# A change to a kernel

A Trainium2 kernel in raw Bass. Each change is traced through the code before it is run; then its result is given, and at the end why.

## The kernel

This version passes the check below. Parts that the changes do not touch are left out, as marked.

~~~python
import numpy as np
import concourse.bass as bass
from concourse import mybir
from contextlib import ExitStack
F32 = mybir.dt.float32
BF16 = mybir.dt.bfloat16
I32 = mybir.dt.int32
ALU = mybir.AluOpType
ACT = mybir.ActivationFunctionType
AX = mybir.AxisListType
P = 128
D = 256
DE = 64
F = D + DE
GT = 1664
G = 8
RG = 8
OG = 4
# ... lines 19 to 24 stand in the diff
EPS = 1e-6
def sizes(n_nodes, n_edges):
    nb = -(-n_nodes // P)
    per_load = max(k for k in range(1, 8) if nb % k == 0)
    return nb, (per_load, -(-n_edges // P)), -(-n_edges // (P * GT)) * GT
def build(nc, x, src, dst, edges, w_message, w_mlp, feature_params, row_params, out, NB, XB, T):
    NG = T // G
    RT = RG * G
    ROUNDS = NG // RG
# ... lines 34 to 47 stand in the diff
    h_table = nc.dram_tensor("h_table", (NB * P, D), F32, kind="Internal").ap()
    dump = nc.dram_tensor("dump", (P, D), F32, kind="Internal").ap()
    x_blocks = x.rearrange("(b p) d -> p b d", p=P)
    h_blocks = h_table.rearrange("(b p) d -> p b d", p=P)
    x_rows = x.rearrange("(p b) d -> p b d", p=P)
    h_rows = h_table.rearrange("(p b) d -> p b d", p=P)
    out_blocks = out.rearrange("(b p) d -> p b d", p=P)
    ctx = ExitStack()
    with ctx:
# ... lines 57 to 60 left out
        def sem(name):
            return ctx.enter_context(nc.semaphore(name))
        steer = sb("steer", [1, NG, W], I32)
        ring = sb("ring", [P, RT, F])
        ring_flat = ring[:, :, :].rearrange("p t f -> p (t f)")
        E_, D_, C_, B_, A_ = range(LAG)
        def in_ring(first, n):
            return [ring[:, first + k, 0:D] for k in range(n)]
# ... lines 69 to 71 left out
        w_end, scaled_end, o_end = in_ring(20, LAG), in_ring(25, LAG), in_ring(30, LAG)
        ST_end = ring_flat[:, 36 * F:36 * F + 3 * P].rearrange("p (c n) -> p c n", n=P)
        few = ring_flat[:, 40 * F:40 * F + 140].rearrange("p (j k) -> p j k", k=20)
        stats_end, mv_end = few[:, :, 0:6], few[:, :, 6:8]
        var_end, std_end, ry_end, rt_end, ru_end, rstd_end = (few[:, :, 8 + k] for k in range(6))
        onehot = sb("onehot", [P, OG * G, P])
        close_hot = sb("close_hot", [P, P])
        src_all = sb("src_all", [P, NG, G], I32)
        dst_f = sb("dst_f", [P, T])
        dst_rel = sb("dst_rel", [P, T + AHEAD * G])
# ... lines 82 to 88 stand in the diff
        last_i = flat[:, T:2 * T].bitcast(I32)
        below = dst_rel[:, 0:T]
        visit_rows = sb("visit_rows", [P, 7, D])
        rel = visit_rows[:, :, :].rearrange("p j f -> p (j f)")[:, 0:T]
        zero_w = sb("zero_w", [P, P], BF16)
        zero_row = sb("zero_row", [P, F], BF16)
        iota_i = sb("iota_i", [P, P], I32)
        iota = sb("iota", [P, P])
        lane_i = sb("lane_i", [P, 1], I32)
        lane = sb("lane", [P, 1])
        block_start_i = sb("block_start_i", [P, NB], I32)
        block_start = sb("block_start", [P, NB])
        parity_i = sb("parity_i", [1, NB], I32)
# ... lines 102 to 104 left out
        visit_sel = sb("visit_sel", [1, NB], I32)
        whole_f = sb("whole_f", [1, 4])
        whole = sb("whole", [1, 4], I32)
        spans = sb("spans", [P, NG])
        widest = sb("widest", [P, 1])
        highest = sb("highest", [P, 1])
        wrong = sb("wrong", [P, 2])
# ... lines 112 to 115 left out
        ok_i = sb("ok_i", [P, 1], I32)
        opened_ok = sb("opened_ok", [1, NG])
        blk_sum = sb("blk_sum", [1, NG])
        at_f = sb("at_f", [1, NG])
        at_g = sb("at_g", [1, NG])
# ... lines 121 to 130 left out
        wm = sb("wm", [P, 3, D])
        wl = sb("wl", [P, 3, 2, D])
        fp = sb("fp", [P, 4, 2])
        rows = sb("rows", [P, 3 * D])
        b2_row = rows[:, 2 * D:3 * D]
        S_cur = sb("S_cur", [P, F])
        ST = sb("ST", [P, 3, P])
        h_in = sb("h_in", [P, D])
# ... lines 139 to 142 left out
        z = sb("z", [P, D])
# ... lines 144 to 149 left out
        o = sb("o", [P, D])
# ... lines 151 to 162 left out
        agg = agg_bank[:, 0:D]
        back = agg_bank[:, D:2 * D]
        zT = z_bank[:, 0:D]
        n_wrong_at = y_bank[:, D:D + 2]
        y = [z_bank[:, D:2 * D], y_bank[:, 0:D]]
        r = [r_bank[:, k * D:(k + 1) * D] for k in range(2)]
        agg_end = {B_: r_bank[:, 0:D], A_: acc_banks[:, 0, 0:D]}
        zT_end = {B_: acc_banks[:, 1, 0:D], A_: st_bank[:, 0:D]}
        y0_end = {B_: acc_banks[:, 1, D:2 * D], A_: st_bank[:, D:2 * D]}
        y1_end = {C_: y_bank[:, 0:D], B_: z_bank[:, D:2 * D], A_: acc_banks[:, 0, 0:D]}
# ... lines 173 to 180 stand in the diff
        raw_src_in = sem("raw_src_in")
        params_in = sem("params_in")
        iotas = sem("iotas")
        setup_step = sem("setup_step")
        lasts_ready = sem("lasts_ready")
        blocks_ready = sem("blocks_ready")
        dst_ready = sem("dst_ready")
        rel_ready = sem("rel_ready")
        wrong_ready = sem("wrong_ready")
        wrong_counted = sem("wrong_counted")
        x_stats_ready = sem("x_stats_ready")
        x_moments_ready = sem("x_moments_ready")
        x_std_ready = sem("x_std_ready")
        x_step = sem("x_step")
        x_norm_ready = sem("x_norm_ready")
        h_ready = sem("h_ready")
        w2_ready = sem("w2_ready")
# ... lines 198 to 209 stand in the diff
        h_in_in = sem("h_in_in")
        late_in = sem("late_in")
        block_closed = sem("block_closed")
        block_saved = sem("block_saved")
        st_done = sem("st_done")
        ST_ready = sem("ST_ready")
        agg_ready = sem("agg_ready")
        back_ready = sem("back_ready")
        moments_ready = sem("moments_ready")
# ... lines 219 to 230 left out
        end_rows_in = sem("end_rows_in")
# ... lines 232 to 249 left out
        engines = ExitStack()
        block = engines.enter_context(nc.Block())
        steer_flat = steer[:, :, :].rearrange("a g n -> a (g n)")
        def registers(eng, n):
            return [eng.alloc_register(f"number{i}_of_{n}") for i in range(n)]
        def numbers(eng, regs, table, start, *tops):
            eng.load(regs, table[0:1, bass.ds(start, len(regs))])
            return [eng.snap(r, min_val=0, max_val=tops[min(k, len(tops) - 1)]) for k, r in enumerate(regs)]
        def floored(eng, to, n):
            eng.reg_alu(to, n, 0, ALU.max)
            return eng.snap(to, min_val=0, max_val=NB - 1)
# ... lines 261 to 305 stand in the diff
                    at = numbers(nc.sync, row_regs, rows_flat, i * P + c * BY_ROW, NB * P - 1)
                    for q in range(BY_ROW):
# ... lines 308 to 326 stand in the diff
                sp.dma_start(out_blocks[:, NB - LAG + b, :], o_end[b]).then_inc(end_stored, 16)
            sp.wait_ge(out_stored, 16 * (NB + 1))
        @block.gpsimd
        def _(pool):
            nc.gpsimd.iota(iota_i[:, :], pattern=[[1, P]], base=0, channel_multiplier=0)
# ... lines 332 to 364 stand in the diff
        def open_acc(at):
            return nc.tensor.matmul(acc_of(at), zero_w[:, :], zero_row[:, :], start=True, stop=True, skip_group_check=True)
        def layer_matmuls(layer, u, to):
            for c in range(2):
                for k in range(2):
                    mm = nc.tensor.matmul(to[:, c * P:(c + 1) * P], wl[:, layer, k, c * P:(c + 1) * P],
                                          u[:, k * P:(k + 1) * P], start=(k == 0), stop=(k == 1))
            return mm
        def transposed(z, to):
# ... lines 374 to 376 left out
        def aggregated(ST, to):
            for c in range(3):
                m = min(P, F - c * P)
                mm = nc.tensor.matmul(to, ST[0:m, c, :], wm[0:m, c, :], start=(c == 0), stop=(c == 2))
            return mm
        def last_layer(u, to):
            for k in range(2):
                mm = nc.tensor.matmul(to, u[:, k * P:(k + 1) * P], wl[:, 2, k, :], start=(k == 0), stop=(k == 1))
            return mm
        def sums_transposed():
            for c in range(3):
                m = min(P, F - c * P)
                t = nc.tensor.transpose(st_bank[0:m, c * P:(c + 1) * P], S_cur[:, c * P:c * P + m], ident[:, :])
            return t
        def pe_visit(pe, n, sel, close):
# ... lines 392 to 402 left out
            open_acc(sel)
# ... lines 404 to 438 left out
        @block.tensor
        def _(pe):
            pe.wait_ge(wrong_ready, 2)
            nc.tensor.matmul(n_wrong_at, ones[:, :], wrong[:, :], start=True, stop=True).then_inc(wrong_counted, 1)
            pe.wait_ge(tables, 1)
            whole_regs = registers(nc.tensor, 3)
            visit_reg, tail_reg = nc.tensor.alloc_register("visit"), nc.tensor.alloc_register("tail")
            passes, tail, tail_sel = numbers(nc.tensor, whole_regs, whole, 0, NB)
            tail = floored(nc.tensor, tail_reg, whole_regs[1])
# ... lines 448 to 499 stand in the diff
                tile(tiles - 1).then_inc(group_free, 1)
            def close_pass():
                nc.tensor.matmul(acc_of(nc.s_assert_within(tail_sel, 0, 1)), zero_w[:, :], zero_row[:, :], start=False,
                                 stop=True, skip_group_check=True).then_inc(block_closed, 1)
            def end_pass(p):
# ... lines 505 to 515 stand in the diff
                with nc.tensor.Fori(1, passes) as p:
                    end_pass(p - 1)
                    with nc.tensor.Fori(0, ROUNDS) as i:
                        for k in range(RG):
                            group(p, i, k, "later")
                pe_end(pe, close_pass)
        def normalised_T(zT, uT):
            for c in range(2):
                op = nc.scalar.activation(uT[:, c * P:(c + 1) * P], zT[:, c * P:(c + 1) * P], ACT.Identity,
                                          scale=fp[:, 2, c:c + 1], bias=fp[:, 3, c:c + 1])
            return op
        def relu_of(layer, y, r):
            for c in range(2):
                op = nc.scalar.activation(r[:, c * P:(c + 1) * P], y[:, c * P:(c + 1) * P], ACT.Relu,
                                          bias=fp[:, layer, c:c + 1])
            return op
        def sums_copied(ST):
            nc.scalar.activation(ST[:, 0:2, :].rearrange("p c n -> p (c n)"), st_bank[:, 0:2 * P], ACT.Copy)
            return nc.scalar.activation(ST[0:DE, 2, :], st_bank[0:DE, 2 * P:3 * P], ACT.Copy)
        def act_visit(act, n, sel, load_at, late_at, store):
            act.wait_ge(moments_ready, n + 1)
            nc.scalar.activation(std[:, :], mv[:, :, 1], ACT.Sqrt, bias=eps[:, 0:1]).then_inc(std_ready, 1)
            act.dma_start(h_in[:, :], h_blocks[:, bass.ds(load_at, 1), :].rearrange("p b d -> p (b d)")).then_inc(h_in_in, 16)
            act.dma_start(h_late[:, :], h_blocks[:, bass.ds(late_at, 1), :].rearrange("p b d -> p (b d)")).then_inc(late_in, 16)
            act.dma_start(x_late[:, :], x_blocks[:, bass.ds(late_at, 1), :].rearrange("p b d -> p (b d)")).then_inc(late_in, 16)
# ... lines 541 to 543 left out
            nc.scalar.activation(S_cur[:, :], acc_of(sel), ACT.Copy).then_inc(block_saved, 1)
# ... lines 545 to 551 left out
        def act_end(act, sel, store):
            def roots(count, first, n):
                act.wait_ge(end_moments, count)
                nc.scalar.activation(std_end[:, first:first + n], mv_end[:, first:first + n, 1], ACT.Sqrt,
                                     bias=eps[:, 0:1]).then_inc(end_std, 1)
            act.wait_ge(moments_ready, NB)
            nc.scalar.activation(std[:, :], mv[:, :, 1], ACT.Sqrt, bias=eps[:, 0:1]).then_inc(std_ready, 1)
            act.wait_ge(block_closed, NB)
            nc.scalar.activation(S_cur[:, :], acc_of(sel), ACT.Copy).then_inc(block_saved, 1)
# ... lines 561 to 586 left out
        @block.scalar
        def _(act):
            nc.scalar.preload_act_table(ACT.Sqrt)
            def x_root(u):
                wide = XB if UNITS[u][0] == "chunk" else G
                act.wait_ge(x_moments_ready, u + 1)
                nc.scalar.activation(x_std[:, u % 2, 0:wide], x_mv[:, u % 2, 0:wide, 1], ACT.Sqrt,
                                     bias=x_eps[:, 0:1]).then_inc(x_std_ready, 1)
            def x_to_h(u):
# ... lines 596 to 630 stand in the diff
            for n in range(LAG):
                sel = numbers(nc.scalar, sel_reg, visit_sel, n, 1)[0]
                act_visit(act, n, sel, max(n - 1, 0), max(n - 4, 0), dump)
            with nc.scalar.Fori(LAG, NB - 1) as n:
                sel = numbers(nc.scalar, sel_reg, visit_sel, n, 1)[0]
                act_visit(act, n, sel, n - 1, n - 4, row(n - LAG))
            sel = numbers(nc.scalar, sel_reg, visit_sel, NB - 1, 1)[0]
            act_end(act, sel, row(NB - 1 - LAG))
        def dve_visit(dve, n, close=None):
            def stepped(k):
                steps = nc.vector.compute_val(n * STEPS + k)
# ... lines 642 to 684 left out
        def dve_end(dve):
# ... lines 686 to 690 left out
            def need(count):
                dve.wait_ge(end_step, count)
# ... lines 693 to 696 left out
            def roots(count, first, n, between=()):
                js = slice(first, first + n)
                dve.wait_ge(end_moments, count)
                step(nc.vector.tensor_scalar(var_end[:, js], mv_end[:, js, 1], EPS, None, ALU.add))
                dve.wait_ge(end_std, count)
                inverse_at = step(nc.vector.reciprocal(ry_end[:, js], std_end[:, js]))
                for j, b in between:
                    scale(j, b)
# ... lines 705 to 711 left out
            def scale(j, b):
                return step(nc.vector.scalar_tensor_tensor(scaled_end[b], w_end[b], mv_end[:, j, 0:1], out_scale,
                                                           ALU.subtract, ALU.mult))
            def finish(j, b):
                nc.vector.scalar_tensor_tensor(o_end[b], scaled_end[b], rstd_end[:, j:j + 1], x_end[:, b, :],
                                               ALU.mult, ALU.add).then_inc(end_out, 1)
            def residual(j, b):
                dve.wait_ge(end_agg, 1 if b == B_ else 2)
                op = nc.vector.scalar_tensor_tensor(v_end[b], agg_end[b], 0.0, h_end[:, b, :], ALU.max, ALU.add)
# ... lines 721 to 743 left out
            scaled_at = scale(1, E_)
# ... lines 745 to 757 left out
            scaled_at = scale(3, D_)
# ... lines 759 to 773 left out
            scale(4, C_)
# ... lines 775 to 778 left out
        def _(dve):
# ... lines 780 to 785 left out
            nc.vector.memset(highest[:, :], -float(P - 1))
            nc.vector.memset(eps[:, :], EPS)
            nc.vector.memset(blk[:, 0:1], 0.0)
            nc.vector.memset(ones[:, :], 1.0)
            nc.vector.memset(zero_w[:, :], 0.0).then_inc(group_free, RG)
# ... lines 791 to 799 left out
            def x_scale(u, k):
                s, wide = u % 2, slice(0, XB if UNITS[u][0] == "chunk" else G)
# ... lines 802 to 806 left out
                elif k == 1:
                    dve.wait_ge(x_step, u * 4 + 1)
                    nc.vector.tensor_tensor(x_t[:, wide], x_y[:, wide], x_var[:, wide], ALU.mult).then_inc(x_step, 1)
                elif k == 2:
                    dve.wait_ge(x_step, u * 4 + 2)
                    nc.vector.scalar_tensor_tensor(x_u[:, wide], x_t[:, wide], -0.5, x_y[:, wide], ALU.mult, ALU.mult).then_inc(x_step, 1)
                elif k == 3:
# ... lines 814 to 816 left out
                elif k == 4:
                    dve.wait_ge(x_step, u * 4 + 4)
                    nc.vector.scalar_tensor_tensor(x_shift[:, s, wide], x_mv[:, s, wide, 0], -1.0, x_rstd[:, s, wide],
                                                   ALU.mult, ALU.mult).then_inc(x_norm_ready, 1)
            def x_aggregate(u):
                dve.wait_ge(x_stats_ready, u + 1)
                if u >= 2:
                    dve.wait_ge(x_norm_ready, u - 1)
                for k in range(XB if UNITS[u][0] == "chunk" else G):
                    op = nc.vector.bn_aggr(x_mv[:, u % 2, k, :], x_stats[:, u % 2, k, :])
                op.then_inc(x_moments_ready, 1)
            def x_moments(u):
# ... lines 829 to 842 stand in the diff
                    if u >= 1 and k == 0:
                        x_aggregate(u - 1)
                    if k >= 2 and left:
                        x_scale(u - 1, left.pop(0))
                for k in left:
                    x_scale(u - 1, k)
            def x_finish():
                x_aggregate(len(UNITS) - 1)
                for k in range(5):
                    x_scale(len(UNITS) - 1, k)
            def cast_iotas():
# ... lines 854 to 860 left out
            def shift_lasts():
                dve.wait_ge(last_in, 16)
                nc.vector.tensor_scalar(last_i[:, :], last_i[:, :], P.bit_length() - 1, None, ALU.arith_shift_right).then_inc(lasts_ready, 1)
            def check_keys():
                dve.wait_ge(blocks_ready, 1)
                dve.wait_ge(dst_ready, 1)
                nc.vector.scalar_tensor_tensor(rel[:, :], blk[:, 1:T + 1], -float(P), dst_f[:, :], ALU.mult, ALU.add)
                nc.vector.scalar_tensor_tensor(below[:, :], blk[:, 0:T], -float(P), dst_f[:, :], ALU.mult, ALU.add).then_inc(rel_ready, 1)
                step(nc.vector.tensor_tensor(spans[:, :], blk[:, G:T + 1:G], blk[:, 0:T:G], ALU.subtract))
                step(nc.vector.tensor_reduce(widest[:, :], spans[:, :], AX.X, ALU.max))
                nc.vector.tensor_scalar(narrow[:, :], widest[:, :], 1.0, None, ALU.is_le)
            def relative_keys():
# ... lines 873 to 877 left out
                step(nc.vector.scalar_tensor_tensor(dst_rel[:, 0:T], blk[:, 1:T + 1], per_block[:, 0:1], dst_f[:, :], ALU.mult, ALU.add))
                nc.vector.tensor_scalar(dst_rel[:, T:T + AHEAD * G], dst_rel[:, 0:AHEAD * G], -float(P), None, ALU.add).then_inc(keys_ready, 1)
            by_group = blk[0:1, 1:T + 1].rearrange("a (g q) -> a g q", q=G)
            opened = blk[0:1, 0:T:G]
            def column(at):
                return at.rearrange("a (g q) -> a g q", q=1)
            def closing_places():
# ... lines 885 to 889 left out
            def steering():
                nc.vector.tensor_scalar(steer[:, :, 0:G], last_i[0:1, :].rearrange("a (g q) -> a g q", q=G), 1, ok_i[0:1, 0:1], ALU.bitwise_and, ALU.bitwise_and)
                nc.vector.tensor_scalar(steer[:, :, AT:AT + 1], column(at_g[:, :]), ok[0:1, 0:1], 0.0, ALU.mult, ALU.max)
                nc.vector.tensor_scalar(steer[:, :, VSEL:VSEL + 1], steer[:, :, VISIT:VISIT + 1], 1, None, ALU.bitwise_and)
                nc.vector.scalar_tensor_tensor(steer[:, :, CLOSES:CLOSES + 1], column(blk[0:1, G:T + 1:G]), ok[0:1, 0:1],
# ... lines 895 to 900 left out
                nc.vector.tensor_copy(whole[:, :], whole_f[:, :]).then_inc(tables, 1)
            def second_layer():
                dve.wait_ge(params_in, PARAMS)
                for k in range(2):
                    op = nc.vector.tensor_tensor(wl[:, 2, k, k * P:(k + 1) * P], wl[:, 2, k, k * P:(k + 1) * P], ident[:, :], ALU.add)
                op.then_inc(w2_ready, 1)
            def first_onehots(a):
                dve.wait_ge(keys_ready, 1)
# ... lines 909 to 929 stand in the diff
            visit_reg, tail_reg = nc.vector.alloc_register("visit"), nc.vector.alloc_register("tail")
            passes, tail = numbers(nc.vector, whole_regs, whole, 0, NB)
            tail = floored(nc.vector, tail_reg, whole_regs[1])
            regs = registers(nc.vector, W - AT)
            def group(p, i, k):
                g = i * RG + k
                at, _, closes, _ = numbers(nc.vector, regs, steer_flat, g * W + AT, G - 1, 1, T)
                visit = floored(nc.vector, visit_reg, regs[VISIT - AT])
                def close():
                    nc.vector.tensor_scalar(close_hot[:, :], iota[:, :],
                                            block_start[:, bass.ds(visit, 1)],
                                            dst_f[:, bass.ds(g * G + at, 1)],
                                            ALU.add, ALU.is_equal).then_inc(close_ready, 1)
                with nc.vector.If(closes > 0):
                    dve_visit(dve, visit, close)
                    nc.vector.nop()
                dve.wait_ge(group_free, p * NG + g + 1 + AHEAD + RG - OG)
                for j in range(G):
                    op = nc.vector.tensor_scalar(onehot[:, ((k + AHEAD) % OG) * G + j, :], iota[:, :],
                                                 dst_rel[:, bass.ds((g + AHEAD) * G + j, 1)], None, ALU.is_equal)
                op.then_inc(onehots, 1)
            with nc.Fori(0, ROUNDS, engines=[mybir.EngineType.DVE], hint_back_edge=True) as i:
                for k in range(RG):
                    group(0, i, k)
            dve.wait_ge(end_rows_in, 32)
            for b in range(LAG):
                nc.vector.tensor_tensor(hb_end[:, b, :], h_end[:, b, :], b2_row, ALU.add)
                op = nc.vector.tensor_tensor(x_end[:, b, :], x_end[:, b, :], rows[:, D:2 * D], ALU.add)
            op.then_inc(end_rows_ready, 1)
            dve_visit(dve, nc.s_assert_within(tail + 0, 0, NB - 1))
            with nc.vector.If(passes < 2):
                dve_end(dve)
            with nc.vector.Else():
                with nc.vector.Fori(1, passes) as p:
                    ends = nc.vector.compute_val(p * NG + AHEAD)
# ... lines 965 to 967 left out
                    keys = nc.vector.compute_val(p + 1)
                    dve.wait_ge(tables, 1)
                    dve.wait_ge(keys_ready, keys)
                    with nc.Fori(0, ROUNDS, engines=[mybir.EngineType.DVE], hint_back_edge=True) as i:
                        for k in range(RG):
                            group(p, i, k)
                    dve_visit(dve, nc.s_assert_within(p + tail, 0, NB - 1))
                dve_end(dve)
        engines.close()
        nc.sync.wait_ge(end_stored, 16 * LAG)
def kernel(**inputs):
# ... lines 979 to 982 left out
    n_nodes, n_edges = a["x"].shape[0], a["src"].shape[0]
    NB, XB, T = sizes(n_nodes, n_edges)
    NG = T // GT
    x = np.zeros((NB * P, D), a["x"].dtype)
    x[:n_nodes] = a["x"]
    src = np.zeros(T * P, a["src"].dtype)
    src[:n_edges] = a["src"]
    dst = np.full(T * P, NB * P - 1, a["dst"].dtype)
    dst[:n_edges] = a["dst"]
    edges = np.zeros((T * P, DE), a["edge_attr_64"].dtype)
    edges[:n_edges] = a["edge_attr_64"]
    wrap = list(range(NG)) + [0]
    src, edges = src.reshape(NG, GT, P), edges.reshape(NG, GT, P, DE)
    by_feature = np.stack([a[L + n] for n in ("mlp_b0", "mlp_b1", "ln_aggr_scale", "ln_aggr_bias")])
    arrays = {
        "x": x,
        "src": np.ascontiguousarray(src[wrap].transpose(0, 2, 1)),
        "dst": np.ascontiguousarray(dst.reshape(T, P).T),
        "edges": np.ascontiguousarray(edges[wrap].transpose(0, 2, 1, 3)),
        "w_message": np.ascontiguousarray(a[L + "W_message"]),
        "w_mlp": np.concatenate([a[L + f"mlp_W{i}"] for i in range(3)]),
        "feature_params": np.ascontiguousarray(by_feature.reshape(4, 2, P).transpose(2, 0, 1)),
        "row_params": np.concatenate([a[L + "ln_out_scale"], a[L + "ln_out_bias"], a[L + "mlp_b2"]]),
    }
    nc = bacc.Bacc("TRN2", target_bir_lowering=False, num_devices=1)
    args = {n: nc.dram_tensor(n, v.shape, mybir.dt.from_np(v.dtype), kind="ExternalInput").ap() for n, v in arrays.items()}
    out = nc.dram_tensor("out", (NB * P, D), F32, kind="ExternalOutput").ap()
    build(nc, **args, out=out, NB=NB, XB=XB, T=T)
    got = run_bass_kernel_spmd(nc, [arrays], core_ids=[0])
    return got.results[0]["out"][:n_nodes]
~~~

## The check

Each version is built for the chip and then run in the instruction-level simulator with its race detector on. The run must end, and the outputs must be finite and agree with the reference within bounds. A version can fail by a data race, a semaphore race, a deadlock, NaN or inf, wrong values, a read of memory that it has not written, or a refusal by the build. The simulator fills memory that was never written with NaN and refuses most reads of bytes that still belong to an earlier tile. The race detector takes semaphore waits and drains, with what follows from them, as order. Queue order serves between TensorE's matmuls and transposes, except in the row-tile case below; on another engine it does not order a compute instruction's write after an earlier compute instruction's read, whatever the distance. It also counts as data races, when nothing orders them, two engines on one PSUM bank and 32-partition quadrant, reads included; two matmuls from different row tiles of one tiling mode into one bank and quadrant; and two Pool instructions in which different Q7 cores both read or both write the same 16 partitions, the cores being counted from each operand's start partition. A wait on an engine's compute instruction covers its earlier compute instructions. Most reads of SBUF or PSUM bytes last written under another tensor's name are refused, padding included.

## Change 1, to the kernel above

~~~diff
--- before.py
+++ after.py
@@ -19,6 +19,9 @@
 PT = 2
 BY_ROW = 32
 XS = 5
+IN_RING = 4
+AT_ONCE = 6
+EG = 0
 AHEAD = 2
 LAG = 5
 EPS_IN = 1e-5
@@ -34,14 +37,22 @@
     XB, real = XB
     ENDS = min(max(real - (NG - 1) * G, 1), G)
     NX = NB // XB
+    RAWS = RG + EG
+    MID = (NG - RAWS - 1) // RG
+    TAIL = NG - RAWS - MID * RG
+    LATE = RG - TAIL
     UNITS = []
     for n in range(NX):
         UNITS.append(("chunk", n))
-        if n < NX - 1 and (NX - n) % 2 == 0 and NX - n <= 6:
+        if n >= NX - 9 and n != NX - 2:
             UNITS.append(("raw", sum(kind == "raw" for kind, _ in UNITS)))
-    UNITS += [("raw", k) for k in range(sum(kind == "raw" for kind, _ in UNITS), RG)]
-    EARLY = UNITS.index(("raw", 1))
+    UNITS += [("raw", k) for k in range(sum(kind == "raw" for kind, _ in UNITS), RAWS)]
     WIDE = max(XB, G)
+    def buffer_of(n):
+        return n if n < IN_RING else IN_RING + (n - IN_RING) % XS
+    def use_of(n):
+        return 1 if n < IN_RING else (n - IN_RING) // XS + 1
+    USES = [sum(buffer_of(n) == s for n in range(NX)) for s in range(IN_RING + XS)]
     PAIRS = G // PT
     AT, VSEL, CLOSES, VISIT, W = G, G + 1, G + 2, G + 3, G + 4
     PARAMS = 16 * 5
@@ -82,7 +93,16 @@
         blk = sb("blk", [P, T + 1])
         xs = sb("xs", [P, XS, XB, D])
         h_end, x_end, hb_end = xs[:, 2, 0:LAG, :], xs[:, 3, 0:LAG, :], xs[:, 4, 0:LAG, :]
-        rows_flat = xs[0:1, 0:2, :, :].rearrange("p s b d -> p (s b d)")[:, 0:ROUNDS * P].bitcast(I32)
+        xs_flat = xs[:, :, :, :].rearrange("p s b d -> p (s b d)")
+        extra = xs_flat[:, 0:max(EG, 1) * G * F].rearrange("p (t f) -> p t f", f=F)
+        rows_flat = xs_flat[0:1, 3 * XB * D:3 * XB * D + ROUNDS * P].bitcast(I32)
+        def staged(n):
+            if n >= IN_RING:
+                return xs[:, (n - IN_RING) % XS, :, :]
+            first = (RG - IN_RING + n) * G * F
+            return ring_flat[:, first:first + XB * D].rearrange("p (b d) -> p b d", d=D)
+        def raw_tile(n, j):
+            return ring[:, n * G + j, :] if n < RG else extra[:, (n - RG) * G + j, :]
         row_src = rows_flat.rearrange("a (i p) -> a i p", p=P)
         flat = onehot[:, :, :].rearrange("p j f -> p (j f)")
         dst_i = flat[:, 0:T].bitcast(I32)
@@ -173,8 +193,8 @@
         back_end = {E_: back, D_: agg, C_: acc_banks[:, 1, 0:D], B_: z_bank[:, 0:D], A_: st_bank[:, 0:D]}
         out_scale = row_bank[:, 0:D]
         out_bias = row_bank[:, D:2 * D]
-        x_in = [sem(f"x_in{i}") for i in range(XS)]
-        h_stored = [sem(f"h_stored{i}") for i in range(XS)]
+        x_in = [sem(f"x_in{i}") for i in range(IN_RING + XS)]
+        h_stored = [sem(f"h_stored{i}") for i in range(IN_RING + XS)]
         dst_in = sem("dst_in")
         last_in = sem("last_in")
         src_in = sem("src_in")
@@ -198,12 +218,13 @@
         rows_ready = sem("rows_ready")
         tables = sem("tables")
         keys_ready = sem("keys_ready")
-        raw_in = [sem(f"raw_in{k}") for k in range(RG)]
+        raw_in = [sem(f"raw_in{k}") for k in range(RAWS)]
         raw_ready = sem("raw_ready")
         row_src_in = sem("row_src_in")
         rows_in = [sem(f"rows_in{c}") for c in range(P // BY_ROW)]
         gathered = [sem(f"gathered{q}") for q in range(RG * PAIRS)]
         edges_in = [sem(f"edges_in{k}") for k in range(RG)]
+        extra_edges_in = [sem(f"extra_edges_in{e}") for e in range(EG)]
         group_free = sem("group_free")
         onehots = sem("onehots")
         close_ready = sem("close_ready")
@@ -261,45 +282,55 @@
         @block.sync
         def _(sp):
             def load_x(n):
-                sp.dma_start(xs[:, n % XS, :, :], x_rows[:, n * XB:(n + 1) * XB, :]).then_inc(x_in[n % XS], 16)
-            def load_edges(k, i, count):
+                sp.dma_start(staged(n), x_rows[:, n * XB:(n + 1) * XB, :]).then_inc(x_in[buffer_of(n)], 16)
+            def load_edges(k, g, count):
                 sp.wait_ge(group_free, count)
-                sp.dma_start(ring[:, k * G:(k + 1) * G, D:F], edges[0, :, bass.ds((i * RG + k) * G, G), :]
+                sp.dma_start(ring[:, k * G:(k + 1) * G, D:F], edges[0, :, bass.ds(g * G, G), :]
                              ).then_inc(edges_in[k], 16)
+            def load_extra_edges(e):
+                sp.dma_start(extra[:, e * G:(e + 1) * G, D:F], edges[0, :, (RG + e) * G:(RG + e + 1) * G, :]
+                             ).then_inc(extra_edges_in[e], 16)
             def load_src(semaphore, first, end):
                 sp.dma_start(src_all[:, first:end, :].rearrange("p g j -> p (g j)"), src[0, :, first * G:end * G]
                              ).then_inc(semaphore, 16)
-            load_src(raw_src_in, 0, RG)
-            load_x(0)
-            load_x(1)
+            def load_params():
+                sp.dma_start(rows[:, :], row_params.partition_broadcast(P)).then_inc(params_in, 16)
+                sp.dma_start(fp[:, :, :], feature_params).then_inc(params_in, 16)
+                sp.dma_start(wl[:, :, :, :].rearrange("p l c n -> p (l c) n"),
+                             w_mlp.rearrange("(k p) n -> p k n", p=P)).then_inc(params_in, 16)
+                sp.dma_start(wm[:, 0:2, :], w_message[0:D, :].rearrange("(c p) n -> p c n", p=P)).then_inc(params_in, 16)
+                sp.dma_start(wm[0:DE, 2, :], w_message[D:F, :]).then_inc(params_in, 16)
+            load_src(raw_src_in, 0, RAWS)
+            for n in range(3):
+                load_x(n)
             sp.dma_start(last_i[:, :], dst[P - 1:P, :].partition_broadcast(P)).then_inc(last_in, 16)
             sp.dma_start(dst_i[:, :], dst).then_inc(dst_in, 16)
-            for n in range(2, XS):
+            for n in range(3, AT_ONCE):
                 load_x(n)
             for n in range(NX):
-                s = n % XS
                 sp.wait_ge(h_ready, n + 1)
-                sp.dma_start(h_rows[:, n * XB:(n + 1) * XB, :], xs[:, s, :, :]).then_inc(h_stored[s], 16)
-                if n in (NX - 4, NX - 2):
-                    load_edges((n - NX + 4) // 2, 0, (n - NX + 4) // 2 + 1)
-                if n == NX - 3:
-                    load_src(src_in, RG, NG)
-                if n >= 1 and n - 1 + XS < NX:
-                    sp.wait_ge(h_stored[(n - 1) % XS], 16 * ((n - 1) // XS + 1))
-                    load_x(n - 1 + XS)
-            sp.dma_start(rows[:, :], row_params.partition_broadcast(P)).then_inc(params_in, 16)
-            sp.dma_start(fp[:, :, :], feature_params).then_inc(params_in, 16)
-            sp.dma_start(wl[:, :, :, :].rearrange("p l c n -> p (l c) n"),
-                         w_mlp.rearrange("(k p) n -> p k n", p=P)).then_inc(params_in, 16)
-            sp.dma_start(wm[:, 0:2, :], w_message[0:D, :].rearrange("(c p) n -> p c n", p=P)).then_inc(params_in, 16)
-            sp.dma_start(wm[0:DE, 2, :], w_message[D:F, :]).then_inc(params_in, 16)
+                sp.dma_start(h_rows[:, n * XB:(n + 1) * XB, :], staged(n)).then_inc(h_stored[buffer_of(n)], 16)
+                if n + AT_ONCE < IN_RING + XS:
+                    load_x(n + AT_ONCE)
+                elif IN_RING + XS <= n + 3 < NX:
+                    sp.wait_ge(h_stored[buffer_of(n + 3)], 16 * (use_of(n + 3) - 1))
+                    load_x(n + 3)
+                if n == NX - 4:
+                    load_src(src_in, RAWS, NG)
+                if n in (NX - 3, NX - 2):
+                    load_edges(n - NX + 3, n - NX + 3, n - NX + 4)
+            load_params()
             for k in range(2, RG):
-                load_edges(k, 0, k + 1)
-            for s in range(XS):
-                sp.wait_ge(h_stored[s], 16 * len(range(s, NX, XS)))
-            for i in range(1, ROUNDS - 1):
-                sp.dma_start(row_src[:, i, :], src[0:1, :, i * RT + RT - 1], allow_slow_non_contiguous=True).then_inc(row_src_in, 16)
-            sp.wait_ge(row_src_in, 16 * (ROUNDS - 2))
+                if k >= RG - IN_RING:
+                    sp.wait_ge(h_stored[k - RG + IN_RING], 16)
+                load_edges(k, k, k + 1)
+            for s in range(IN_RING + XS):
+                sp.wait_ge(h_stored[s], 16 * USES[s])
+            for e in range(EG):
+                load_extra_edges(e)
+            for i in range(1, MID + 1):
+                sp.dma_start(row_src[:, i, :], src[0:1, :, i * RT + RT - 1 + EG * G], allow_slow_non_contiguous=True).then_inc(row_src_in, 16)
+            sp.wait_ge(row_src_in, 16 * MID)
             row_regs = registers(nc.sync, BY_ROW)
             def load_rows(i):
                 for c in range(P // BY_ROW):
@@ -308,19 +339,22 @@
                         lane_at = c * BY_ROW + q
                         sp.dma_start(ring[lane_at:lane_at + 1, RT - 1, 0:D], h_table[bass.ds(at[q], 1), :]
                                      ).then_inc(rows_in[c], 16)
-            with nc.Fori(1, ROUNDS - 1, engines=[mybir.EngineType.SP], hint_back_edge=True) as i:
+            with nc.Fori(1, MID + 1, engines=[mybir.EngineType.SP], hint_back_edge=True) as i:
                 for k in range(RG):
-                    load_edges(k, i, i * RG + k + 1)
+                    load_edges(k, i * RG + k + EG, i * RG + k + EG + 1)
                 load_rows(i)
-            for k in range(RG):
-                load_edges(k, ROUNDS - 1, (ROUNDS - 1) * RG + k + 1)
+            sp.dma_start(h_end, h_blocks[:, NB - LAG:NB, :]).then_inc(end_rows_in, 16)
+            sp.dma_start(x_end, x_blocks[:, NB - LAG:NB, :]).then_inc(end_rows_in, 16)
+            for k in range(TAIL):
+                g = NG - TAIL + k
+                load_edges(k, g, g + 1)
             sp.wait_ge(tables, 1)
             passes = numbers(nc.sync, registers(nc.sync, 1), whole, 0, NB)[0]
             with nc.sync.If(passes > 1):
                 with nc.sync.Fori(1, passes) as p:
                     with nc.sync.Fori(0, ROUNDS) as i:
                         for k in range(RG):
-                            load_edges(k, i, p * NG + i * RG + k + 1)
+                            load_edges(k, i * RG + k, p * NG + i * RG + k + 1 + LATE)
                 nc.sync.nop()
             for k, b in enumerate((E_, D_, C_, B_, A_)):
                 sp.wait_ge(end_out, k + 1)
@@ -332,33 +366,50 @@
             nc.gpsimd.iota(lane_i[:, :], pattern=[[1, 1]], base=0, channel_multiplier=1)
             nc.gpsimd.iota(parity_i[:, :], pattern=[[1, NB]], base=0, channel_multiplier=0)
             nc.gpsimd.iota(block_start_i[:, :], pattern=[[P, NB]], base=0, channel_multiplier=0).then_inc(iotas, 1)
-            def gather(g, rows, semaphores, count=G):
+            def gather(g, k, rows, semaphores, count=G):
                 for j in range(count):
                     nc.gpsimd.indirect_dma_start(
-                        out=ring[:, g % RG * G + j, 0:D], out_offset=None, in_=rows,
+                        out=ring[:, k * G + j, 0:D], out_offset=None, in_=rows,
                         in_offset=bass.IndirectOffsetOnAxis(ap=src_all[:, g, j:j + 1], axis=0),
                     ).then_inc(semaphores[j // PT], 16)
-            def landed(g):
-                return gathered[g % RG * PAIRS:(g % RG + 1) * PAIRS]
+            def gather_extra(e):
+                staged_until = -1
+                for j in range(e * G, (e + 1) * G):
+                    s = ((j + 1) * F - 1) // (XB * D)
+                    if s > staged_until:
+                        pool.wait_ge(h_stored[IN_RING + s], 16 * USES[IN_RING + s])
+                        staged_until = s
+                    nc.gpsimd.indirect_dma_start(
+                        out=extra[:, j, 0:D], out_offset=None, in_=x,
+                        in_offset=bass.IndirectOffsetOnAxis(ap=src_all[:, RG + e, j % G:j % G + 1], axis=0),
+                    ).then_inc(raw_in[RG + e], 16)
+            def landed(k):
+                return gathered[k * PAIRS:(k + 1) * PAIRS]
             pool.wait_ge(raw_src_in, 16)
-            for g in range(RG):
-                pool.wait_ge(group_free, g + 1)
-                gather(g, x, [raw_in[g]] * PAIRS)
+            for k in range(RG):
+                pool.wait_ge(group_free, k + 1)
+                if k >= RG - IN_RING:
+                    pool.wait_ge(h_stored[k - RG + IN_RING], 16)
+                gather(k, k, x, [raw_in[k]] * PAIRS)
+            for e in range(EG):
+                gather_extra(e)
             pool.wait_ge(src_in, 16)
-            for s in range(XS):
-                pool.wait_ge(h_stored[s], 16 * len(range(s, NX, XS)))
-            for g in range(RG, NG):
-                pool.wait_ge(group_free, g + 1)
-                gather(g, h_table, landed(g), ENDS if g == NG - 1 else G - 1 if g % RG == RG - 1 and g < NG - RG else G)
+            for s in range(IN_RING + XS):
+                pool.wait_ge(h_stored[s], 16 * USES[s])
+            for g in range(RAWS, NG):
+                k = (g - RAWS) % RG
+                pool.wait_ge(group_free, g + 1 - (EG if g < RAWS + RG else 0))
+                by_row = k == RG - 1 and g < NG - TAIL
+                gather(g, k, h_table, landed(k), ENDS if g == NG - 1 else G - 1 if by_row else G)
             pool.wait_ge(tables, 1)
             passes = numbers(nc.gpsimd, registers(nc.gpsimd, 1), whole, 0, NB)[0]
             with nc.gpsimd.If(passes > 1):
                 with nc.gpsimd.Fori(1, passes) as p:
                     for g in range(NG):
-                        freed = nc.gpsimd.compute_val(p * NG + g + 1)
+                        freed = nc.gpsimd.compute_val(p * NG + g + 1 + LATE)
                         pool.wait_ge(src_in, 16)
                         pool.wait_ge(group_free, freed)
-                        gather(g, h_table, landed(g))
+                        gather(g, g % RG, h_table, landed(g % RG))
                 nc.gpsimd.nop()
         def acc_of(at):
             return acc_banks[:, bass.ds(at, 1), 0:F].rearrange("p a f -> p (a f)")
@@ -448,52 +499,60 @@
             regs = registers(nc.tensor, W)
             for a in range(2):
                 open_acc(a)
-            def group(p, i, k, last_by, tiles=G):
-                g = i * RG + k
+            def group(p, i, k, fetched, tiles=G):
+                offset = {"raw": 0, "extra": RG, "SP": EG, "tail": EG, "later": 0}[fetched]
+                g = i * RG + k + offset
                 steered = numbers(nc.tensor, regs, steer_flat, g * W, *[1] * G, G - 1, 1, T)
                 closes, visit = steered[CLOSES], floored(nc.tensor, visit_reg, regs[VISIT])
-                pe.wait_ge(edges_in[k], (p * ROUNDS + i + 1) * 16)
+                hot = (k + offset) % OG * G
+                rhs = extra if fetched == "extra" else ring
+                uses = i if fetched in ("SP", "tail") else (p - 1) * ROUNDS + i + 1 + MID + (1 if k < TAIL else 0)
+                if fetched == "extra":
+                    pe.wait_ge(extra_edges_in[k], 16)
+                elif fetched == "raw":
+                    pe.wait_ge(edges_in[k], 16)
+                else:
+                    pe.wait_ge(edges_in[k], (uses + 1) * 16)
                 pe.wait_ge(onehots, p * NG + g + 1)
-                if last_by == "raw":
-                    pe.wait_ge(raw_ready, k + 1)
+                if fetched in ("raw", "extra"):
+                    pe.wait_ge(raw_ready, k + offset + 1)
                 def rows_of(j):
-                    rounds = p * ROUNDS + i
                     slot = k * G + j
                     pair = slot // PT
-                    if last_by == "raw":
+                    if fetched in ("raw", "extra"):
                         return
-                    if slot == RT - 1 and last_by == "SP":
+                    if slot == RT - 1 and fetched == "SP":
                         for c in range(P // BY_ROW):
-                            pe.wait_ge(rows_in[c], rounds * (16 * BY_ROW))
+                            pe.wait_ge(rows_in[c], uses * (16 * BY_ROW))
                         return
                     if slot % PT:
                         return
-                    if last_by == "SP" and pair == RG * PAIRS - 1:
-                        pe.wait_ge(gathered[pair], rounds * (16 * (PT - 1)))
+                    if fetched == "SP" and pair == RG * PAIRS - 1:
+                        pe.wait_ge(gathered[pair], uses * (16 * (PT - 1)))
                         return
                     short = 0
-                    if k == RG - 1 and last_by != "SP":
-                        short = PT - min(max(ENDS - j, 0), PT)
-                        if pair == RG * PAIRS - 1:
-                            short += ROUNDS - 2
-                    pe.wait_ge(gathered[pair], rounds * (16 * PT) - short * 16)
+                    if k == TAIL - 1 and fetched != "SP":
+                        short += PT - min(max(ENDS - j, 0), PT)
+                    if pair == RG * PAIRS - 1:
+                        short += MID
+                    pe.wait_ge(gathered[pair], uses * (16 * PT) - short * 16)
                 def tile(j):
                     at = steered[j]
-                    return nc.tensor.matmul(acc_of(at), onehot[:, (k % OG) * G + j, :], ring[:, k * G + j, :],
+                    return nc.tensor.matmul(acc_of(at), onehot[:, hot + j, :], rhs[:, k * G + j, :],
                                             start=False, stop=True, skip_group_check=True)
                 def close():
                     pe.wait_ge(close_ready, visit + 1)
                     at = steered[AT]
                     sel = steered[VSEL]
-                    rhs = ring[:, bass.ds(at + k * G, 1), :].rearrange("p a f -> p (a f)")
-                    nc.tensor.matmul(acc_of(sel), close_hot[:, :], rhs, start=False, stop=True,
+                    closing = rhs[:, bass.ds(at + k * G, 1), :].rearrange("p a f -> p (a f)")
+                    nc.tensor.matmul(acc_of(sel), close_hot[:, :], closing, start=False, stop=True,
                                      skip_group_check=True).then_inc(block_closed, 1)
                 for j in range(tiles - 1):
                     rows_of(j)
                     tile(j)
                 rows_of(tiles - 1)
                 with nc.tensor.If(closes > 0):
-                    if last_by == "raw":
+                    if fetched == "raw":
                         pe.wait_ge(params_in, PARAMS)
                         pe.wait_ge(w2_ready, 1)
                     pe_visit(pe, visit, steered[VSEL], close)
@@ -505,11 +564,13 @@
                 pe_visit(pe, nc.s_assert_within(p + tail, 0, NB - 1), nc.s_assert_within(tail_sel, 0, 1), close_pass)
             for k in range(RG):
                 group(0, 0, k, "raw")
-            with nc.Fori(1, ROUNDS - 1, engines=[mybir.EngineType.PE], hint_back_edge=True) as i:
+            for e in range(EG):
+                group(0, 0, e, "extra")
+            with nc.Fori(1, MID + 1, engines=[mybir.EngineType.PE], hint_back_edge=True) as i:
                 for k in range(RG):
                     group(0, i, k, "SP")
-            for k in range(RG):
-                group(0, ROUNDS - 1, k, "last", ENDS if k == RG - 1 else G)
+            for k in range(TAIL):
+                group(0, MID + 1, k, "tail", ENDS if k == TAIL - 1 else G)
             with nc.tensor.If(passes < 2):
                 pe_end(pe, close_pass)
             with nc.tensor.Else():
@@ -596,35 +657,40 @@
                 kind, n = UNITS[u]
                 act.wait_ge(x_norm_ready, u + 1)
                 for k in range(XB if kind == "chunk" else G):
-                    at = xs[:, n % XS, k, :] if kind == "chunk" else ring[:, n * G + k, 0:D]
+                    at = staged(n)[:, k, :] if kind == "chunk" else raw_tile(n, k)[:, 0:D]
                     op = nc.scalar.activation(at, at, ACT.Relu, scale=x_rstd[:, u % 2, k:k + 1], bias=x_shift[:, u % 2, k:k + 1])
                 op.then_inc(h_ready if kind == "chunk" else raw_ready, 1)
-            act.wait_ge(lasts_ready, 1)
-            nc.scalar.activation(blk[:, 1:T + 1], last_i[:, :], ACT.Copy).then_inc(blocks_ready, 1)
+            def blocks_of_tiles():
+                act.wait_ge(lasts_ready, 1)
+                nc.scalar.activation(blk[:, 1:T + 1], last_i[:, :], ACT.Copy).then_inc(blocks_ready, 1)
+            def destinations():
+                act.wait_ge(dst_in, 16)
+                nc.scalar.activation(dst_f[:, :], dst_i[:, :], ACT.Copy).then_inc(dst_ready, 1)
+            def wrong_keys():
+                act.wait_ge(rel_ready, 1)
+                nc.scalar.activation(rel[:, :], rel[:, :], ACT.Relu, bias=highest[:, 0:1],
+                                     accum_out=wrong[:, 0:1]).then_inc(wrong_ready, 1)
+                nc.scalar.activation(below[:, :], below[:, :], ACT.Relu, scale=-1.0,
+                                     accum_out=wrong[:, 1:2]).then_inc(wrong_ready, 1)
+            keys = {5: blocks_of_tiles, 6: destinations, 8: wrong_keys}
             x_root(0)
-            act.wait_ge(dst_in, 16)
-            nc.scalar.activation(dst_f[:, :], dst_i[:, :], ACT.Copy).then_inc(dst_ready, 1)
-            for u in range(1, len(UNITS)):
+            x_to_h(0)
+            x_root(1)
+            for u in range(2, len(UNITS)):
                 x_root(u)
-                if u == 2:
-                    act.wait_ge(rel_ready, 1)
-                    nc.scalar.activation(rel[:, :], rel[:, :], ACT.Relu, bias=highest[:, 0:1],
-                                         accum_out=wrong[:, 0:1]).then_inc(wrong_ready, 1)
-                    nc.scalar.activation(below[:, :], below[:, :], ACT.Relu, scale=-1.0,
-                                         accum_out=wrong[:, 1:2]).then_inc(wrong_ready, 1)
                 x_to_h(u - 1)
+                if u in keys:
+                    keys[u]()
             act.wait_ge(params_in, PARAMS)
             nc.scalar.activation(row_bank[:, :], rows[:, 0:2 * D], ACT.Copy).then_inc(rows_ready, 1)
-            for s in range(XS):
-                act.wait_ge(h_stored[s], 16 * len(range(s, NX, XS)))
+            for s in range(IN_RING + XS):
+                act.wait_ge(h_stored[s], 16 * USES[s])
             act.dma_start(h_in[:, :], h_blocks[:, 0, :]).then_inc(h_in_in, 16)
             act.dma_start(h_late[:, :], h_blocks[:, 0, :]).then_inc(late_in, 16)
             act.dma_start(x_late[:, :], x_blocks[:, 0, :]).then_inc(late_in, 16)
             act.dma_start(dump, o[:, :]).then_inc(out_stored, 16)
             x_to_h(len(UNITS) - 1)
             act.wait_ge(tables, 1)
-            act.dma_start(h_end, h_blocks[:, NB - LAG:NB, :]).then_inc(end_rows_in, 16)
-            act.dma_start(x_end, x_blocks[:, NB - LAG:NB, :]).then_inc(end_rows_in, 16)
             sel_reg = registers(nc.scalar, 1)
             def row(b):
                 return out_blocks[:, bass.ds(b, 1), :].rearrange("p b d -> p (b d)")
@@ -829,14 +895,14 @@
                 kind, n = UNITS[u]
                 count = XB if kind == "chunk" else G
                 if kind == "chunk":
-                    dve.wait_ge(x_in[n % XS], 16 * (n // XS + 1))
+                    dve.wait_ge(x_in[buffer_of(n)], 16 * use_of(n))
                 else:
                     dve.wait_ge(raw_in[n], 16 * G)
                 if u >= 2:
                     dve.wait_ge(x_moments_ready, u - 1)
                 left = [] if u == 0 else list(range(5))
                 for k in range(count):
-                    rows_at = xs[:, n % XS, k, :] if kind == "chunk" else ring[:, n * G + k, 0:D]
+                    rows_at = staged(n)[:, k, :] if kind == "chunk" else raw_tile(n, k)[:, 0:D]
                     op = nc.vector.bn_stats(x_stats[:, u % 2, k, :], rows_at)
                     if k == count - 1:
                         op.then_inc(x_stats_ready, 1)
@@ -909,21 +975,14 @@
                 for j in range(a * G, (a + 1) * G):
                     op = nc.vector.tensor_scalar(onehot[:, j, :], iota[:, :], dst_rel[:, j:j + 1], None, ALU.is_equal)
                 op.then_inc(onehots, 1)
-            parts = {0: cast_iotas, 1: check_keys, 3: relative_keys, 4: closing_places, 5: steering}
+            parts = {2: cast_iotas, 4: shift_lasts, 7: check_keys, 10: relative_keys, 11: closing_places, 12: steering,
+                     14: lambda: first_onehots(0), 16: lambda: first_onehots(1)}
             for u in range(len(UNITS)):
-                if u == EARLY:
-                    for late in range(u, max(parts) + 1):
-                        parts[late]()
-                    first_onehots(0)
-                elif u == EARLY + 2:
-                    first_onehots(1)
                 x_moments(u)
-                if u < EARLY and u in parts:
+                if u in parts:
                     parts[u]()
-                if u == 0:
-                    shift_lasts()
+            x_finish()
             second_layer()
-            x_finish()
             dve.wait_ge(tables, 1)
             dve.wait_ge(rows_ready, 1)
             whole_regs = registers(nc.vector, 2)
~~~

### Trace

**Step 1. Hunks.**
- Constants: `IN_RING = 4`, `AT_ONCE = 6`, `EG = 0`.
- Sizes: `RAWS`, `MID`, `TAIL`, `LATE`, a new `UNITS` order, `buffer_of`, `use_of`, `USES`.
- Views: `rows_flat` moves from `xs` buffers 0-1 to 3-4; `extra` is new; `staged` puts chunks 0-3 in ring groups 4-7.
- Semaphores: `x_in` and `h_stored` grow from 5 to 9 each; `extra_edges_in` is empty.
- SP: new load order, and end rows are loaded after the row loop.
- Pool: gathers 4-7 wait on `h_stored`.
- PE: counts are rewritten through `uses`.
- ACT: key work moves into `keys`; the end-row DMAs leave.
- DVE: `parts` is respaced, and `x_finish` comes before `second_layer`.

**Step 2. Sizes.** With T = 1664, NG = 208 and ROUNDS = 26. RAWS = 8, MID = 199 // 8 = 24, TAIL = 208 - 8 - 192 = 8, LATE = 0. The old `rows_flat` needed 3328 floats in two buffers of XB·256, so XB = 7 and a buffer is 1792 floats. Larger T would not fit there. NX is not printed; at least 9 is needed, since at n = 2 `load_x(8)` is issued unguarded. The UNITS condition admits n = NX-9 to NX-3 and NX-1, eight raws, the last after the last chunk. That gives NX+8 units, at least 17, so part 16 is reached.

**Step 3. Do the staging views stay in bounds?** `first = (4 + n) * 2560`, and the chunk takes 1792 floats of a 2560-float group. Chunk 3 ends at 7·2560 + 1792 = 19712 of 20480. `rows_flat` spans 5376 to 8704 of 8960. `extra` is a 2560-float view that no EG = 0 loop touches. No tensor grows. Eight semaphores are added; the Trainium skill's overview gives 256 per core, and the printed lists are well below that, though some declarations are left out.

**Step 4. Load chain.** Chunks 0-5 are issued first, and n = 0, 1, 2 issue 6, 7, 8 into buffers 6, 7, 8, all first uses. Trips n = 3 to 5 load nothing. At n = 6, chunk 9 goes to buffer 4, waiting for `h_stored[4] >= 16*(2-1)`; chunk 4's store was issued at n = 4. At n = 7, chunk 10 waits on buffer 5. The last load is at n = NX-4. DVE waits `x_in[buffer_of(n)]` at `16*use_of(n)`. Could two DMAs fill one count? The DMA page warns of exactly that, but a buffer's second load follows the full wait on its store, which follows `h_ready`, which follows the first `x_in` wait. Each semaphore has one load or store outstanding.

**Step 5. Can raw data overwrite a staged chunk?** Ring group 4 holds chunk 0. Pool has `if k >= RG - IN_RING: pool.wait_ge(h_stored[k - RG + IN_RING], 16)`, so k = 4 waits for chunk 0 and k = 7 for chunk 3. SP has the same wait before `load_edges`. The early calls at NX-3 and NX-2 use k = 0 and 1, outside staging. The store follows ACT's in-place Relu, which follows DVE's statistics, so the full store count covers every earlier access. Closed.

**Step 6. ACT and DVE order.** ACT's root(u) needs aggregate(u), done in `x_moments(u+1)`. Keys[5] needs `lasts_ready` from part 4. Part 7 needs `blocks_ready` (keys[5]) and `dst_ready` (keys[6]). Keys[6] follows root(6), fed by aggregate(6) inside `x_moments(7)`, already issued, and x_to_h(5), fed by `x_moments(6)`. Keys[8] needs `rel_ready` from part 7, and root(8) is fed in `x_moments(9)`. Part 10 may wait on `wrong_counted`; its waits are left out, but that chain is complete by then. Unit 0's rearrangement gives root(0), to_h(0), root(1), root(2), to_h(1): root(u) still stands behind to_h(u-2), so `x_rstd[u % 2]` is free before scale(u), provided the left-out lines wait on `x_std_ready` as their names suggest.

**Step 7. Tail of the pipeline.** ACT's last loop trip runs root(last) before to_h of chunk NX-1, which makes `h_ready` NX. Root(last) needs the aggregate in `x_finish`. SP loads the parameters only after `h_ready` NX. With `second_layer` first there would be a cycle; the changed lines call `x_finish()` before `second_layer()`. ACT's later wait on `params_in` and all `h_stored` precedes only x_to_h of raw 7, which no store needs. No cycle.

**Step 8. Onehot aliases.** `first_onehots(0)` writes flat 0-1023, over `dst_i`; ACT's read ended at `dst_ready`, taken in part 7. `first_onehots(1)` writes 1024-2047, over `last_i` from 1664. DVE's own last reader is `steering` at part 12, and queue order does not protect a write after a read. Between them the x_scale waits in `x_moments(13)` to `(16)`, such as `dve.wait_ge(x_step, u * 4 + 1)`, name later DVE instructions and cover it.

**Step 9. `rows_flat` against the end rows.** SP now writes `x_end` straight after its row loop. In relative floats `x_end` is 0-1279, which is rows i = 0 to 9, and `hb_end` is 1792-3071, rows 14 to 23. The last read, i = 24, takes 3072-3199 and touches neither. Are reads through i = 23 ordered? At i = 24, k = 7, `group_free >= 200` counts the initial 8 plus groups 0-191, and group 191's matmul waited `rows_in` for round 23, whose DMAs used those registers. The row_src DMAs were waited to 16·24 before reading, and their own writes followed all `h_stored`. `h_end` in buffer 2 meets no row index. DVE waits `end_rows_in` 32 before adding, and SP issues them without needing DVE's end, so no deadlock arises.

**Step 10. Row and edge counts.** Raw takes edges at 16. SP round 1 has uses = 1, edges 32, gathered 32, last pair 16, rows 512. Round 24: edges 400, last pair 384. Tail uses = 25: edges 416, gathered 800, last pair less 24·16. Pool's short groups are k = 7 with g < 200, rounds 1-24, so 24 are missing: agreement. `ENDS` shortens k = 7 only. Later p = 1, i = 0: uses = 0 + 0 + 1 + 24 + 1 = 26, edges 432, the old 27·16. The `hot` slot is k % 4, matching DVE. Row source index is unchanged at EG = 0.

**Step 11. Other places.** PE's wait for parameters in raw closes is kept. ACT's `tables` wait stays. The end-row DRAM read follows SP's full `h_stored` waits. The parameters reach DVE and ACT by their own waits. PSUM assignments are untouched. Pool's normal gathers keep the src and all-store waits.

**Step 12. Forecast.** No fault is found. The riskiest access is the `x_end` write over `rows_flat` bytes, closed by `load_edges(k, i * RG + k + EG, i * RG + k + EG + 1)` with its `group_free` wait and by row 24 lying beyond `hb_end`. Left-out waits in `x_scale` and `relative_keys` are the remaining doubt. The version is expected to pass.

Verdict before the run: it passes the check (chance of passing: 85 in 100).

### Result

The version passed the check. It also gave the right result on a Trainium2 chip.

## Why change 1 passed

A near version deadlocked:

~~~text
DeadlockException: Deadlock detected!
simulate(): machine quiescent with 16 timeline(s) still parked — deadlock:
  core 0 I-106: parked on SemWait { wait: SyncWait { sync_type: semaphore, id: 136, ant_name: Some("h_ready"), wait_mode: sem_ge_imm, wait_value: Some(14), wait_reg: None }, receive_overhead_ns: 0 }
  core 0 I-12624: parked on SemWait { wait: SyncWait { sync_type: semaphore, id: 189, ant_name: Some("edges_in2"), wait_mode: sem_ge_imm, wait_value: Some(16), wait_reg: None }, receive_overhead_ns: 12 }
[cut]
~~~

From that version to this one:

~~~diff
--- before.py
+++ after.py
@@ -982,6 +982,6 @@
                 if u in parts:
                     parts[u]()
+            x_finish()
             second_layer()
-            x_finish()
             dve.wait_ge(tables, 1)
             dve.wait_ge(rows_ready, 1)
~~~

The easiest place to break was the end of the normalising pipeline. The new `UNITS` ends with chunk NX-1 and then raw 7. ACT runs `x_root(u)` before `x_to_h(u - 1)`, so its last trip needs `x_moments_ready` for raw 7 before it can finish chunk NX-1. That count comes only from `x_aggregate(len(UNITS) - 1)` inside `x_finish()`.

The near version put `second_layer()` first, and that begins with `dve.wait_ge(params_in, PARAMS)`. SP reaches `load_params()` only after `sp.wait_ge(h_ready, n + 1)` has passed for the last chunk. The cycle is DVE on `params_in`, SP on `h_ready`, and ACT on `x_moments_ready`, which DVE has yet to raise.

The message prints SP's wait, `h_ready` at 14 (likely NX = 14, the last chunk), and PE's wait, `edges_in2` at 16. Group 2's edges are loaded after `load_params()`. The DVE and ACT waits are likely among the lines cut.

In this version `x_finish()` stands before `second_layer()`, which breaks the cycle. The passing kernel had the bad order too, but its `UNITS` put several raw units after the last chunk, so ACT finished that chunk without `x_finish()`. The rule is from the code: an engine's stream stops at a wait, so nothing behind it can feed the wait.

The trace in hindsight. Step 7 decided it: it named the exact cycle and the call order that avoids it, and the near run shows that cycle's SP side. One clause there is false: ACT's wait "precedes only x_to_h of raw 7". It also precedes the `row_bank` copy with `rows_ready`, the first `h_in`, `h_late`, `x_late` and `dump` DMAs and all visits. None of these feeds `h_ready` or `params_in`, so the conclusion stands.

The other counts recompute: `group_free` 200, edges 400, 416 and 432, the last pair's 384, and row 24 at 3072 to 3199. Step 6 rested on left-out `x_scale` waits and guessed at `wrong_counted`. The simulator pass settles both doubts for the checker; the chip run shows a right result in that run.

To carry over. When the order of pipelined units changes so that the last producing unit moves next to the end, check which call drains the pipeline and that no wait on data loaded after that unit's result stands in front of it.
